# A change to a kernel

A Trainium2 kernel in raw Bass for eight cores. Each change is traced through the code before it is run; then its result is given, and at the end why.

## The inputs

From the reference program:

~~~python
kernel_name = 'mk_xattn_seq_d2_seqx_r8_2a8e5c'
~~~

The reference program's inputs, by name, type and shape, before any split over the cores:

~~~text
x: float32 [128, 64, 128]
ctx_768: float32 [128, 64, 96]
mask_BxS2_if1: int32 [128, 64]
L0_xattn_wq1: float32 [1024, 128]
L0_xattn_wk1: float32 [1024, 128]
L0_xattn_wv1: float32 [1024, 128]
L0_xattn_wo1: float32 [128, 1024]
L0_xattn_bo1: float32 [128]
L0_xattn_wq2: float32 [1024, 128]
L0_xattn_wk2: float32 [1024, 96]
L0_xattn_wv2: float32 [1024, 96]
L0_xattn_wo2: float32 [128, 1024]
L0_xattn_bo2: float32 [128]
L0_xattn_w_geglu: float32 [1024, 128]
L0_xattn_b_geglu: float32 [1024]
L0_xattn_w_ffout: float32 [128, 512]
L0_xattn_b_ffout: float32 [128]
L0_xattn_ln1_g: float32 [128]
L0_xattn_ln1_b: float32 [128]
L0_xattn_ln2_g: float32 [128]
L0_xattn_ln2_b: float32 [128]
L0_xattn_ln3_g: float32 [128]
L0_xattn_ln3_b: float32 [128]
L1_xattn_Wq: float32 [128, 1024]
L1_xattn_Wk: float32 [96, 1024]
L1_xattn_Wv: float32 [96, 1024]
L1_xattn_Wo: float32 [1024, 128]
L1_xattn_gamma: float32 [128]
L1_xattn_beta: float32 [128]
~~~

## The kernel

This version passes the check below. Parts that the changes do not touch are left out, as marked.

~~~python
from contextlib import ExitStack
import numpy as np
import concourse.bass as bass
from concourse import mybir
from concourse.alu_op_type import AluOpType as ALU
F32 = mybir.dt.float32
F32R = mybir.dt.float32r
I32 = mybir.dt.int32
ACT = mybir.ActivationFunctionType
AX_X = mybir.AxisListType.X
NCORES = 8
P = 128
ALL_NB, SEQ, D = 128, 64, 128
NB = ALL_NB // NCORES
CD = 96
BPG = 4
TOK = BPG * SEQ
TPG = TOK // P
NG = NB // BPG
ROWS = NB * SEQ
TILES = ROWS // P
# ... lines 22 to 27 left out
HALF = 512
class Attn:
    def __init__(self, name, first, heads, kw, ctx, scale):
        self.name, self.first, self.heads, self.kw, self.ctx, self.scale = name, first, heads, kw, ctx, scale
        self.narrow = heads == 16
        self.fills = ([0, 1, 2, 3], [4, 5, 6, 7]) if self.narrow else ([0, 1], [2, 3])
        self.wide = heads * SEQ
SELF = Attn("self", 0, 16, D, False, 64 ** -0.5)
CROSS = Attn("cross", NG, 16, CD, True, 64 ** -0.5)
LAST = Attn("last", 2 * NG, 8, CD, True, 128 ** -0.5)
STEPS = range(-2, LAST.first + NG + 2)
NARROW_UNITS = 2 * LAST.first
UNITS = 2 * (LAST.first + NG)
def attn(v):
    for a in (SELF, CROSS, LAST):
        if a.first <= v < a.first + NG:
            return a
    return None
def group(v):
    return v - attn(v).first
def unit_attn(u):
    return attn(u // 2) if 0 <= u < UNITS else None
def narrow(u):
    return 0 <= u < NARROW_UNITS
def scored(v, s):
    if s % 2 or not attn(v):
        return []
    if not attn(v + 1):
        return [2 * v, 2 * v + 1] if s == 0 else []
    return [2 * v + s // 2]
def scores_total(u):
    return 4 * min(u + 1, NARROW_UNITS) + 2 * max(u + 1 - NARROW_UNITS, 0)
def pv_total(u):
    return 4 * (u + 1)
FFN_NORM, END_NORM = 2 * NG, 3 * NG
def norm_slots(m):
# ... lines 64 to 78 stand in the diff
    return f if 0 <= f < NG else None
def fills(v, p):
    return [("query", v + 1, k) for k in attn(v + 1).fills[p]] if attn(v + 1) else []
def turns(u):
# ... lines 83 to 98 stand in the diff
    if f is not None:
        ffn = [("up", f, 0), ("up", f, 1)] if p == 1 else [("ffn_head", f)]
    if late(v):
        uses = q[0:1] + ffn + q[1:2] if p == 1 else val + ffn + q
    else:
        uses = q[2:3] + val[0:1] + ffn + q[3:4] + val[1:2]
# ... lines 105 to 111 left out
NORMED = {}
SPLIT_USES = ("head", "ffn_head", "fold_qk", "fold_last")
BANKS = 4
RING = {}
HIGHS = {}
for _v in STEPS:
    for _s in range(4):
        for _u in second_half(_v, _s) if _s % 2 else first_half(_v, _s):
            RING[_u] = len(RING)
            if _u[0] == "ffn_head" or _u[0] == "head" and attn(_u[1]) is not LAST:
# ... lines 122 to 135 stand in the diff
def matmul3(pe, out, w, v):
    (w_hi, w_lo), (v_hi, v_lo) = w, v
    pe.matmul(out, w_lo, v_hi, start=True, stop=False)
    pe.matmul(out, w_hi, v_lo, start=False, stop=False)
    return pe.matmul(out, w_hi, v_hi, start=False, stop=True)
def wait(eng, sem, value):
    if value > 0:
        eng.wait_ge(sem, value)
VECS = ("L1_xattn_gamma", "L1_xattn_beta", "L0_xattn_bo1", "L0_xattn_bo2", "L0_xattn_b_ffout")
NORM_COLS = ("ln1_g", "ln1_b", "ln2_g", "ln2_b", "ln3_g", "ln3_b")
def build(nc, t, out):
    with ExitStack() as stack:
        def sb(name, shape, dt=F32):
            return stack.enter_context(nc.sbuf_tensor(name, shape, dt))
        def sem(name):
            return stack.enter_context(nc.semaphore(name))
        def hi_lo(name, shape):
            return [sb(f"{name}_{n}", shape, F32R) for n in ("hi", "lo")]
        ps_s = stack.enter_context(nc.psum_tensor("ps_s", [P, 2 * HALF], F32))
        ps_o = stack.enter_context(nc.psum_tensor("ps_o", [P, 2 * HALF], F32))
# ... lines 156 to 164 left out
        xrow = sb("xrow", [P, 2, TPG, D])
# ... lines 166 to 172 left out
        moments = sb("moments", [P, TPG, 2])
        rstd = sb("rstd", [P, TPG])
        varp = sb("varp", [P, TPG])
        eps = sb("eps", [P, TPG])
        carrier = sb("carrier", [P, 1])
        mhalf = sb("mhalf", [P, TPG])
        any_key = sb("any_key", [P, TILES])
        last_eps = sb("last_eps", [P, TILES])
        row_eps = sb("row_eps", [P, TILES])
# ... lines 182 to 186 left out
        orow = sb("orow", [P, 2, TPG, D])
        w_split = {a.name: hi_lo(f"w_{a.name}", [P, 24, P]) for a in (SELF, CROSS)}
        wo_t = {a.name: sb(f"wo_{a.name}", [P, 8, D]) for a in (SELF, CROSS)}
        fold_qk = hi_lo("fold_qk", [P, LAST.heads, CD])
        wg_t = [w[:, 0:8, :] for w in w_split["self"]]
# ... lines 192 to 198 stand in the diff
        def views(buf, *parts):
            found, at = [], 0
            for rows, k, n in parts:
                found.append(buf[0:rows, at:at + k * n].rearrange("p (k n) -> p k n", k=k))
                at += k * n
            return found
        raw_self = raw_a[:, :].rearrange("p (k n) -> p k n", k=24)
# ... lines 206 to 208 left out
        def normed(use):
            if use[0] == "ffn_head":
                return FFN_NORM + use[1]
            return None if attn(use[1]) is LAST else use[1]
        def scale_shift(m):
            at = 2 * (m // NG)
            return norm_cols[:, at:at + 1], norm_cols[:, at + 1:at + 2]
        def out_bias(m):
# ... lines 217 to 224 stand in the diff
        ident_ready, const_ready, mask_step = sem("ident_ready"), sem("const_ready"), sem("mask_step")
        ones_ready = sem("ones_ready")
        self_high, self_low = sem("self_high"), sem("self_low")
        split_high, split_low = sem("split_high"), sem("split_low")
        ring_done, ring_high = sem("ring_done"), sem("ring_high")
        ring_free = [sem(f"ring_free{i}") for i in range(BANKS)]
        scores_done, max_done, shifted, exp_done = sem("scores_done"), sem("max_done"), sem("shifted"), sem("exp_done")
        sum_done, recip_done, prob_ready = sem("sum_done"), sem("recip_done"), sem("prob_ready")
        pv_done, ot_copied = sem("pv_done"), sem("ot_copied")
        half_added, resid_done = sem("half_added"), sem("resid_done")
        stat, var_ready, scaled_ready, rstd_ready = sem("stat"), sem("var_ready"), sem("scaled_ready"), sem("rstd_ready")
        centred, rows_ready, biased = sem("centred"), sem("rows_ready"), sem("biased")
        def ring_bank(use):
            return ps_ring[RING[use] % BANKS]
        def ring_release(use):
            return ring_free[RING[use] % BANKS]
        def ring_filled(eng, use):
            eng.wait_ge(ring_done, RING[use] + 1)
        def ring_empty(eng, use):
            wait(eng, ring_release(use), RING[use] // BANKS)
        def ring_read(eng, uses):
            for bank in range(BANKS):
# ... lines 247 to 252 stand in the diff
            return x[:, g * TPG:(g + 1) * TPG, :]
        def flat(rows):
            return rows.rearrange("p t d -> p (t d)")
        def split_job(job):
            name, c = job
            if name == "ctx":
                part = slice(512 * c, 512 * c + 512)
                return kt[0:CD, part], ct[0][0:CD, part], ct[1][0:CD, part]
            if name == "wg":
                return (w[:, 4 * c:4 * c + 4, :] for w in (wg_raw, *wg_t))
# ... lines 263 to 271 stand in the diff
            if kind == "fold_qk":
                ps = bank[:, 0:4 * CD].rearrange("p (k r) -> p k r", k=4)
                mm = [(ps[:, k, :], wq_last[:, 4 * c + k, :], wk_last[:, 4 * c + k, :]) for k in range(4)]
                return ps, mm, [w[:, 4 * c:4 * c + 4, :] for w in fold_qk]
            ps = bank[0:CD, :].rearrange("p (k r) -> p k r", k=4)
            mm = [(ps[:, k, :], wv_last[:, 4 * c + k, :], wo_last[:, 4 * c + k, :]) for k in range(4)]
            return ps, mm, [w[0:CD, 4 * c:4 * c + 4, :] for w in fold_vo]
        def head_parts(use):
            ps = ring_bank(use)[:, 0:TOK]
# ... lines 281 to 286 left out
        def _(sp):
            xr = t["x"].rearrange("b s d -> (b s) d").rearrange("(t p) d -> p t d", p=P)
            orows = out.rearrange("b s d -> (b s) d").rearrange("(t p) d -> p t d", p=P)
# ... lines 290 to 302 stand in the diff
            sp.wait_ge(scores_done, scores_total(0))
            sp.dma_start(kt[0:CD, :], t["ctx"]).then_inc(ctx_loaded, 16)
            for name, at, rows in (("wq2", 0, P), ("wk2", 8, CD), ("wv2", 16, CD)):
                sp.dma_start(raw_cross[0:rows, at:at + 8, :], chunks(name)).then_inc(cross_loaded, 16)
            sp.wait_ge(scores_done, scores_total(2))
            sp.dma_start(wo_t["cross"][:, :, :], chunks("wo2")).then_inc(wo_loaded, 16)
            for e in range(2):
                sp.dma_start(mask_h[64 * e:64 * e + 64, :, :],
                             t["mask"].rearrange("(t e) s -> e t s", e=2)[e:e + 1].to_broadcast([64, TILES, SEQ]))\
                    .then_inc(mask_loaded, 16)
            sp.dma_start(mask_i, t["mask"].rearrange("(a b) s -> a (b s)", a=1)).then_inc(mask_loaded, 16)
# ... lines 314 to 330 stand in the diff
            for _ in range(WARM_UP):
                pe.matmul(ps_o[:, 0:P], ident[:, :], ident[:, :], start=True, stop=True)
            def head(use):
# ... lines 334 to 341 left out
                if m is not None:
                    pe.wait_ge(rows_ready, m + 1)
                for k in range(TPG):
# ... lines 345 to 355 stand in the diff
                for o, w, v in fold_parts(use)[1]:
                    last = pe.matmul(o, w, v, start=True, stop=True)
                last.then_inc(ring_done, 1)
# ... lines 359 to 365 stand in the diff
                for j in range(2):
                    c = 2 * i + j + (FC if kind == "gate" else 0)
                    last = matmul3(pe, ring_bank(use)[:, j * TOK:(j + 1) * TOK], [w[:, c, :] for w in wg_t],
# ... lines 369 to 380 left out
                last.then_inc(ring_done, 1)
            def queries(use):
                _, v, k = use
# ... lines 384 to 392 stand in the diff
                    ring_read(pe, LAST_FOLDS)
                rows = [f[:, v % 2, :] for f in xt]
                keys = [f[0:CD, tokens(v, 0, BPG)] for f in ct] if a.ctx else rows
# ... lines 396 to 402 stand in the diff
                last.then_inc(ring_done, 1)
            def scores(u):
                v, p = divmod(u, 2)
                a, par = attn(v), v % 2
                if p == 0:
                    ring_read(pe, [k for b in range(2) for k in fills(v - 1, b)])
                if narrow(u):
                    wait(pe, shifted, u)
                    for m in range(4):
                        for e in range(2):
                            for c in range(2):
                                for r in range(2):
                                    part, at = slice(64 * r, 64 * r + 64), (2 * p + e) * SEQ
                                    mm = pe.matmul(ps_s[64 * c:64 * c + 64, r * HALF + (2 * m + e) * SEQ:r * HALF + (2 * m + e + 1) * SEQ],
                                                   qk[part, par, 2 * m + c, at:at + SEQ],
                                                   qk[part, par, 2 * m + c, TOK + at:TOK + at + SEQ], start=True, stop=True)
                                    if (m, e) == (3, 1):
                                        mm.then_inc(scores_done, 1)
                    return
                wait(pe, shifted, max(u - 1, NARROW_UNITS))
                if p == 0:
                    pe.wait_ge(mask_step, MASK_STEPS)
                    pe.wait_ge(ones_ready, min(group(v), 1) + 1)
                for m in range(4):
                    for e in range(2):
                        for c in range(2):
                            b, h, at = 2 * p + e, 2 * m + c, p * HALF + (2 * m + e) * SEQ
                            mm = pe.matmul(ps_s[64 * c:64 * c + 64, at:at + SEQ], yt[0:a.kw + 1, par, b, h * SEQ:(h + 1) * SEQ],
                                           kt[0:a.kw + 1, tokens(v, b, 1)], start=True, stop=True)
                            if (m, e) == (3, 1):
                                mm.then_inc(scores_done, 1)
            def turn(use):
                _, u, h = use
                pe.wait_ge(prob_ready, u + 1)
                ring_empty(pe, use)
                for m in range(4):
                    at = h * HALF + m * P
                    last = pe.transpose(ring_bank(use)[:, m * P:(m + 1) * P], prob[:, u % 2, at:at + P], ident[:, :])
                last.then_inc(ring_done, 1)
            def values(use):
                _, u, h = use
# ... lines 444 to 450 stand in the diff
                if a.ctx:
                    keys = [f[0:CD, tokens(v, 2 * p, 2)] for f in ct]
                else:
# ... lines 454 to 457 left out
            def heads_out(u):
# ... lines 459 to 461 left out
                if narrow(u):
                    wait(pe, ot_copied, u)
                    for j in range(8):
                        for e in range(2):
                            for r in range(2):
                                part, h, at = slice(64 * e, 64 * e + 64), 2 * j + r, r * HALF + j * SEQ
                                mm = pe.matmul(ps_o[64 * r:64 * r + 64, e * HALF + j * SEQ:e * HALF + (j + 1) * SEQ],
                                               vt[part, u % 2, h * 64:(h + 1) * 64], pt[part, u % 2, at:at + SEQ],
                                               start=True, stop=True)
                                if j == 7:
                                    mm.then_inc(pv_done, 1)
                    return
# ... lines 474 to 484 stand in the diff
                                mm.then_inc(pv_done, 1)
            def project(use):
                u = use[1]
                a = unit_attn(u)
                if u in (2 * SELF.first, 2 * CROSS.first):
                    pe.wait_ge(wo_loaded, 16 if a is SELF else 32)
# ... lines 491 to 495 left out
            for v in STEPS:
                f = ffn_group(v)
                for s in range(4):
                    p, u = s // 2, 2 * v + s // 2
                    q, ffn = fills(v, p), p == 1 and f is not None
                    if s % 2 == 0:
# ... lines 502 to 506 left out
                        if late(v):
                            if p == 0 and attn(v + 1) is LAST:
                                head(("head", v + 1))
                            if p == 1:
                                for use in value_uses(u):
                                    values(use)
# ... lines 513 to 520 stand in the diff
                    if late(v):
                        if p == 0:
                            for use in value_uses(u):
# ... lines 524 to 555 left out
        def queries_out(eng, copy, use):
# ... lines 557 to 559 left out
            if a.narrow:
                copy(qk[:, par, k, :], ring_bank(use)[:, :]).then_inc(ring_release(use), 1)
            else:
                copy(yt[0:a.kw, par, :, 2 * k * SEQ:(2 * k + 2) * SEQ].rearrange("p b (h i) -> p b h i", h=2),
                     ring_bank(use)[0:a.kw, :].rearrange("p (h b i) -> p b h i", h=2, b=BPG)).then_inc(ring_release(use), 1)
        def turn_out(eng, copy, use):
            _, u, h = use
            ring_filled(eng, use)
            if u >= 2:
                eng.wait_ge(pv_done, pv_total(u - 2))
            copy(pt[:, u % 2, h * HALF:(h + 1) * HALF], ring_bank(use)[:, :]).then_inc(ring_release(use), 1)
        def values_out(eng, copy, use):
            _, u, h = use
            ring_filled(eng, use)
            if u >= 2:
                eng.wait_ge(pv_done, pv_total(u - 2))
            copy(vt[:, u % 2, h * HALF:(h + 1) * HALF], ring_bank(use)[:, :]).then_inc(ring_release(use), 1)
        @block.scalar
        def _(act):
            def copy(dst, src):
# ... lines 580 to 605 stand in the diff
                a = unit_attn(u)
                act.wait_ge(shifted, u + 1)
                p = prob[:, u % 2, 0:a.wide]
                act.activation(p, p, ACT.Exp, scale=a.scale).then_inc(exp_done, 1)
            def heads_copied(u):
                act.wait_ge(pv_done, pv_total(u))
                if u > 0:
                    ring_filled(act, ("proj", u - 1))
                copy(ot[:, :, :].rearrange("p j (e q) -> p e j q", e=2),
                     ps_o[:, :].rearrange("p (e j q) -> p e j q", e=2, j=8)).then_inc(ot_copied, 1)
            split_self(0)
            split_self(1)
            for v in STEPS:
# ... lines 619 to 624 stand in the diff
                        if use[0] == "query" and on_act(use):
                            queries_out(act, copy, use)
                        elif use[0] == "turn" and on_act(use):
                            turn_out(act, copy, use)
                        elif use[0] == "value":
                            values_out(act, copy, use)
                        elif use[0] == "gate":
# ... lines 632 to 640 stand in the diff
                        split_self(4)
                        split_self(5)
                    if (v, s) in SPLITS:
# ... lines 644 to 648 left out
                        raw, hi, _ = split_job(job)
                        copy(hi, raw).then_inc(split_high, 1)
        @block.vector
        def _(dve):
            def copy(dst, src):
                return dve.tensor_copy(dst, src)
            def low(use):
                ps, (hi, lo) = head_parts(use) if "head" in use[0] else fold_parts(use)[::2]
                m = normed(use) if "head" in use[0] else None
                if m is None:
                    dve.wait_ge(ring_high, HIGHS[use] + 1)
                    dve.tensor_tensor(lo, ps, hi, ALU.subtract).then_inc(ring_release(use), 1)
                    return
                if m == 0:
# ... lines 663 to 674 stand in the diff
                    dve.wait_ge(x_second, 16)
                elif m == 2:
                    dve.wait_ge(x_rest, 16)
                elif m >= END_NORM:
# ... lines 679 to 711 stand in the diff
                u = use[1]
                ring_filled(dve, use)
# ... lines 714 to 734 stand in the diff
                ring_read(dve, [("gate", f, i)])
                ring_filled(dve, use)
                if i == 0 and f > 0:
                    ring_filled(dve, ("down", f - 1))
                for j in range(2):
                    c = 2 * i + j
                    ins = dve.scalar_tensor_tensor(out=hidden[:, c, :], in0=ring_bank(use)[:, j * TOK:(j + 1) * TOK],
                                                   scalar=cols[:, c:c + 1], in1=gate_t[:, c, :], op0=ALU.add, op1=ALU.mult)
                ins.then_inc(ring_release(use), 1)
            def add_down(use):
                f = use[1]
                ring_filled(dve, use)
                dve.wait_ge(biased, FFN_NORM + f + 1)
                xs = flat(rows_of(f))
                dve.tensor_tensor(xs, ring_bank(use)[:, 0:TOK], xs, ALU.add).then_inc(ring_release(use), 1)
            def split_self(n):
                raw, hi, lo = self_split(n)
                dve.wait_ge(self_high, n + 1)
                dve.tensor_tensor(lo, raw, hi, ALU.subtract).then_inc(self_low, 1)
            def mask_rows():
                dve.wait_ge(mask_loaded, 48)
                dve.wait_ge(ctx_loaded, 16)
                dve.tensor_scalar(kt[CD:CD + 1, :], mask_i, 0.0, MASKED, ALU.is_equal, ALU.mult).then_inc(mask_step, 1)
# ... lines 758 to 761 left out
                dve.tensor_scalar(last_eps[:], any_key[:], 0.0, -3e38, ALU.is_equal, ALU.mult).then_inc(mask_step, 1)
                dve.wait_ge(mask_step, 4)
                dve.tensor_scalar(row_eps[:], last_eps[:], 10.0, None, ALU.mult).then_inc(mask_step, 1)
                dve.wait_ge(mask_step, 5)
                dve.tensor_tensor(last_eps[:], row_eps[:], row_eps[:], ALU.subtract).then_inc(mask_step, 1)
                dve.wait_ge(mask_step, 6)
                dve.tensor_scalar(row_eps[:], last_eps[:], EPS, None, ALU.add).then_inc(mask_step, 1)
# ... lines 769 to 781 stand in the diff
                dve.tensor_tensor(p, ps, top.unsqueeze(2).to_broadcast([P, a.heads, SEQ]), ALU.subtract).then_inc(shifted, 1)
            def sums(u):
                p, _, total = heads_of(u, prob)
                dve.wait_ge(exp_done, u + 1)
                dve.tensor_reduce(total, p, AX_X, ALU.add).then_inc(sum_done, 1)
                dve.wait_ge(sum_done, u + 1)
                dve.reciprocal(total, total).then_inc(recip_done, 1)
            dve.memset(mhalf[:], -0.5).then_inc(const_ready, 1)
            dve.memset(eps[:], EPS).then_inc(const_ready, 1)
            for v in STEPS:
                f = ffn_group(v)
                for s in range(4):
                    stats_of, rows_for = STATS_AT.get((v, s)), ROWS_AT.get((v, s))
# ... lines 795 to 811 stand in the diff
                            for w in scored(v, s - 1):
                                sums(w)
# ... lines 814 to 826 left out
                        if stats_of in FFN_NORMS:
                            norm_stats(stats_of)
                        if ffn:
# ... lines 830 to 841 stand in the diff
                        split_self(4)
                        split_self(5)
# ... lines 844 to 846 left out
        def _(pool):
# ... lines 848 to 851 left out
            pool.wait_ge(const_ready, 2)
            def root(m):
# ... lines 854 to 864 stand in the diff
                pool.wait_ge(rows_ready, m + 1)
                xs = rows_of(norm_group(m))
                pool.tensor_tensor(xs, xs, out_bias(m).unsqueeze(1).to_broadcast([P, TPG, D]), ALU.add).then_inc(biased, 1)
            def weigh(u):
# ... lines 869 to 871 left out
                pool.tensor_tensor(p, p, ssum[:, u % 2, 0:a.heads].unsqueeze(2).to_broadcast([P, a.heads, SEQ]),
                                   ALU.mult).then_inc(prob_ready, 1)
            for v in STEPS:
                for s in range(4):
                    if s % 2:
                        for w in scored(v, s - 1):
# ... lines 878 to 883 stand in the diff
                        raw, hi, lo = split_job(SPLITS[(v, s)])
                        pool.wait_ge(split_high, SPLIT_AT[SPLITS[(v, s)]] + 1)
                        pool.tensor_tensor(lo, raw, hi, ALU.subtract).then_inc(split_low, 1)
                    if (v, s) in ONES_AT:
                        k = ONES_AT[(v, s)]
                        pool.wait_ge(scores_done, scores_total(2 * (LAST.first - 2 + k) + 1))
                        pool.wait_ge(biased, v + 3)
                        pool.memset(yt[CD:CD + 1, k, :, 0:LAST.heads * SEQ], 1.0).then_inc(ones_ready, 1)
                        pool.wait_ge(ones_ready, k + 1)
def kernel(**inputs):
    import concourse.bacc as bacc
    from concourse.bass_utils import run_bass_kernel_spmd
    def whole(name):
        return np.asarray(inputs[name])
    def rows_in_chunks(w):
        return w.reshape(-1, P, w.shape[1]).transpose(1, 0, 2).reshape(P, -1)
# ... lines 900 to 906 stand in the diff
        "w_geglu": l0("w_geglu").T, "w_ffout": rows_in_chunks(l0("w_ffout").T), "b_geglu": l0("b_geglu").reshape(-1, P).T,
        "norm_cols": np.stack([l0(n) for n in NORM_COLS], axis=1),
        "vecs": np.broadcast_to(np.concatenate([whole(n) for n in VECS])[None], (P, len(VECS) * D)),
# ... lines 910 to 921 left out
~~~

## The check

Each version is built for the chip and then run in the instruction-level simulator with its race detector on. The run must end, and the outputs must be finite and agree with the reference within bounds. A version can fail by a data race, a semaphore race, a deadlock, NaN or inf, wrong values, a read of memory that it has not written, or a refusal by the build. The simulator fills memory that was never written with NaN and refuses most reads of bytes that still belong to an earlier tile.

## Change 1, to the kernel above

~~~diff
--- before.py
+++ after.py
@@ -64,15 +64,21 @@
     if m < FFN_NORM:
         return (m - 2, 0), (m - 2, 1)
     ready = m - FFN_NORM + CROSS.first + 1 if m < END_NORM else m - END_NORM + LAST.first + 1
-    return (ready, 3), (ready + 1, 0)
-NORMS = range(END_NORM + NG)
+    return (ready, 3), (ready + 1, 0 if m < END_NORM else 1)
+NORMS = range(END_NORM + NG - 1)
+TAIL_NORMS = range(END_NORM + NG - 1, END_NORM + NG + 1)
+LAST_STEP = LAST.first + NG - 1
 FFN_NORMS = range(FFN_NORM, END_NORM)
 STATS_AT = {norm_slots(m)[0]: m for m in NORMS}
 ROWS_AT = {norm_slots(m)[1]: m for m in NORMS}
 ONES_AT = {(LAST.first - 1, 2): 0, (LAST.first, 2): 1}
 BIAS_AT = {(0, 0): 0, (0, 1): 1} | {(m - 2, 2): m for m in range(2, END_NORM)}
 def norm_group(m):
-    return m % NG
+    return NG - 1 if m in TAIL_NORMS else m % NG
+def norm_tiles(m):
+    return range(m - TAIL_NORMS[0], m - TAIL_NORMS[0] + 1) if m in TAIL_NORMS else range(TPG)
+def stats_total(m):
+    return sum(len(norm_tiles(k)) + 1 for k in range(m)) + len(norm_tiles(m))
 FOLDS = {(4, 0): [("fold_qk", 0), ("fold_qk", 1)], (5, 0): [("fold_last", 0), ("fold_last", 1)]}
 def ffn_group(v):
     f = v - CROSS.first - 2
@@ -83,16 +89,20 @@
     return [("turn", u, h) for h in range(2 if narrow(u) else 1)] if unit_attn(u) else []
 def late(v):
     return attn(v + 1) is LAST or attn(v) is LAST
+def turned(v, s):
+    u = 2 * v + s // 2
+    return [u - 1] + ([u] if (v, s) == (LAST_STEP, 2) else []) if u < UNITS else []
 def value_uses(u):
     return [("value", u, h) for h in range(2)] if unit_attn(u) else []
 def first_half(v, s):
     p, u, f = s // 2, 2 * v + s // 2, ffn_group(v)
+    turn = [use for w in turned(v, s) for use in turns(w)]
     uses = [("gate", f, 0), ("gate", f, 1)] if p == 1 and f is not None else []
     if late(v):
         if p == 0 and attn(v + 1) is LAST:
             uses.append(("head", v + 1))
-        return uses + (value_uses(u) if p == 1 else []) + turns(u - 1)
-    return uses + fills(v, p)[0:2] + turns(u - 1) + FOLDS.get((v, s), [])
+        return uses + (value_uses(u) if p == 1 else []) + turn
+    return uses + fills(v, p)[0:2] + turn + FOLDS.get((v, s), [])
 def second_half(v, s):
     p, u, f = s // 2, 2 * v + s // 2, ffn_group(v)
     q, val, ffn = fills(v, p), value_uses(u), []
@@ -122,14 +132,16 @@
                 NORMED[_u] = len(NORMED)
             if _u[0] in SPLIT_USES:
                 HIGHS[_u] = len(HIGHS)
-SELF_SPLITS = [("q", 0), ("k", 0), ("q", 1), ("k", 1), ("v", 0), ("v", 1)]
+SELF_SPLITS, QK_SPLITS = 6, 4
 SPLITS = {(0, 3): ("ctx", 0), (1, 0): ("ctx", 1), (1, 1): ("q", 0), (1, 2): ("k", 0), (1, 3): ("q", 1), (2, 0): ("k", 1),
           (2, 1): ("v", 0), (2, 3): ("v", 1), (3, 1): ("wg", 0), (3, 2): ("wg", 1)}
 SPLIT_AT = {job: n for n, job in enumerate(SPLITS.values())}
 PART = {"q": 0, "k": 8, "v": 16}
 def on_act(use):
     if use[0] == "query":
-        return use[2] % 2 == 0 or (attn(use[1]).narrow and use[1] > 0)
+        if attn(use[1]) is LAST:
+            return use[2] == 0 or use[2] == 2 and ffn_group(use[1] - 1) is None
+        return use[2] % 2 == 0 or use[1] > 0
     if use[0] == "turn":
         return not narrow(use[1]) or use[2] == 0
     return use[0] == "value"
@@ -192,7 +204,6 @@
         fold_vo = [w[:, 8:16, :] for w in w_split["self"]]
         wf_t = sb("wf_t", [P, FC, P])
         norm_cols = sb("norm_cols", [P, len(NORM_COLS)])
-        turned = sb("turned", [P, TOK])
         vecs = sb("vecs", [P, len(VECS), D])
         cols = sb("cols", [P, 2 * FC])
         raw_a, raw_b = sb("raw_a", [P, 24 * P]), sb("raw_b", [P, 24 * P])
@@ -217,8 +228,8 @@
             return vecs[:, 2 + m // NG, :]
         x_first, x_second, x_rest = sem("x_first"), sem("x_second"), sem("x_rest")
         cols_loaded, vecs_loaded, mask_loaded, ctx_loaded = sem("cols_loaded"), sem("vecs_loaded"), sem("mask_loaded"), sem("ctx_loaded")
-        low_done = sem("low_done")
-        self_loaded = [sem(f"self_loaded{i}") for i in range(3)]
+        scaled = sem("scaled")
+        self_loaded = [sem(f"self_loaded{i}") for i in range(QK_SPLITS + 1)]
         wo_loaded, cross_loaded = sem("wo_loaded"), sem("cross_loaded")
         last_loaded, ffn_loaded = sem("last_loaded"), sem("ffn_loaded")
         out_sent = [sem("out_sent0"), sem("out_sent1")]
@@ -247,6 +258,8 @@
                 found = [RING[u] // BANKS for u in uses if RING[u] % BANKS == bank]
                 if found:
                     eng.wait_ge(ring_free[bank], max(found) + 1)
+        def last_bank(u):
+            return ps_s if u == UNITS - 1 else ps_o
         def tokens(v, batch, n):
             return slice(group(v) * TOK + batch * SEQ, group(v) * TOK + (batch + n) * SEQ)
         def rows_of(g):
@@ -263,9 +276,7 @@
             at, rows = PART[name] + 4 * c, P if name == "q" else CD
             return (w[0:rows, at:at + 4, :] for w in (raw_cross, *w_split["cross"]))
         def self_split(n):
-            name, c = SELF_SPLITS[n]
-            at = PART[name] + 4 * c
-            return (w[:, at:at + 4, :] for w in (raw_self, *w_split["self"]))
+            return (w[:, 4 * n:4 * n + 4, :] for w in (raw_self, *w_split["self"]))
         def fold_parts(use):
             kind, c = use
             bank = ring_bank(use)
@@ -290,13 +301,13 @@
             def chunks(name, c=0, n=8):
                 return t[name].rearrange("p (k n) -> p k n", k=8)[:, c:c + n, :]
             sp.dma_start(rows_of(0), xr[:, 0:TPG, :]).then_inc(x_first, 16)
-            for c in range(2):
-                for name, at in (("wq1", 0), ("wk1", 8)):
-                    sp.dma_start(raw_self[:, at + 4 * c:at + 4 * c + 4, :], chunks(name, 4 * c, 4)).then_inc(self_loaded[c], 16)
-                if c == 0:
+            for n in range(QK_SPLITS):
+                at = slice(4 * n, 4 * n + 4)
+                sp.dma_start(raw_self[:, at, :], t["wqk1"].rearrange("p (k n) -> p k n", k=16)[:, at, :]).then_inc(self_loaded[n], 16)
+                if n == 0:
                     sp.dma_start(norm_cols[:, :], t["norm_cols"]).then_inc(cols_loaded, 16)
             sp.dma_start(rows_of(1), xr[:, TPG:2 * TPG, :]).then_inc(x_second, 16)
-            sp.dma_start(raw_self[:, 16:24, :], chunks("wv1")).then_inc(self_loaded[2], 16)
+            sp.dma_start(raw_self[:, 16:24, :], chunks("wv1")).then_inc(self_loaded[QK_SPLITS], 16)
             sp.dma_start(x[:, 2 * TPG:TILES, :], xr[:, 2 * TPG:TILES, :]).then_inc(x_rest, 16)
             sp.dma_start(flat(vecs[:]), t["vecs"]).then_inc(vecs_loaded, 16)
             sp.dma_start(wo_t["self"][:, :, :], chunks("wo1")).then_inc(wo_loaded, 16)
@@ -314,17 +325,19 @@
             sp.dma_start(cols[:, :], t["b_geglu"]).then_inc(ffn_loaded, 16)
             sp.dma_start(wf_t[:, :, :], t["w_ffout"].rearrange("p (k n) -> p k n", k=FC)).then_inc(ffn_loaded, 16)
             sp.wait_ge(scores_done, scores_total(4))
-            sp.wait_ge(self_low, len(SELF_SPLITS))
+            sp.wait_ge(self_low, SELF_SPLITS)
             for dst, name in ((wq_last, "wq3"), (wk_last, "wk3"), (wv_last, "wv3")):
                 sp.dma_start(dst, chunks(name)).then_inc(last_loaded, 16)
             sp.wait_ge(split_low, SPLIT_AT[("v", 1)] + 1)
             for dst, name in ((wg_raw, "w_geglu"), (wo_last, "wo3")):
                 sp.dma_start(dst, chunks(name)).then_inc(last_loaded, 16)
-            for g in range(NG):
-                sp.wait_ge(rows_ready, END_NORM + g + 1)
-                sp.dma_start(orows[:, g * TPG:(g + 1) * TPG, :], orow[:, g % 2, :, :]).then_inc(out_sent[g % 2], 16)
+            for m in (*NORMS[END_NORM:], *TAIL_NORMS):
+                g, tiles = norm_group(m), norm_tiles(m)
+                sp.wait_ge(rows_ready, m + 1)
+                sp.dma_start(orows[:, g * TPG + tiles[0]:g * TPG + tiles[-1] + 1, :], orow[:, g % 2, tiles[0]:tiles[-1] + 1, :])\
+                    .then_inc(out_sent[g % 2], 16)
             for p in range(2):
-                sp.wait_ge(out_sent[p], 16 * (NG // 2))
+                sp.wait_ge(out_sent[p], 16 * (NG // 2 + p))
         @block.tensor
         def _(pe):
             pe.wait_ge(ident_ready, 2)
@@ -345,11 +358,6 @@
                     src = xrow[:, m % 2, k, :] if m is not None else x[:, group(use[1]) * TPG + k, :]
                     last = pe.transpose(ring_bank(use)[:, k * P:(k + 1) * P], src, ident[:, :])
                 last.then_inc(ring_done, 1)
-            def head_split(use):
-                if normed(use) is None:
-                    ring_read(pe, [use])
-                else:
-                    pe.wait_ge(low_done, NORMED[use] + 1)
             def fold(use):
                 pe.wait_ge(last_loaded, 16 * 5)
                 ring_empty(pe, use)
@@ -359,7 +367,7 @@
             def gate_or_up(use):
                 kind, f, i = use
                 if kind == "gate":
-                    head_split(("ffn_head", f))
+                    ring_read(pe, [("ffn_head", f)])
                     if f == 0:
                         pe.wait_ge(split_low, SPLIT_AT[("wg", 1)] + 1)
                 ring_empty(pe, use)
@@ -384,9 +392,9 @@
                 a = attn(v)
                 ring_empty(pe, use)
                 if k == 0:
-                    head_split(("head", v))
-                if v == SELF.first and k in (0, 4):
-                    pe.wait_ge(self_low, 2 if k == 0 else 4)
+                    ring_read(pe, [("head", v)])
+                if v == SELF.first and k % 2 == 0:
+                    pe.wait_ge(self_low, k // 2 + 1)
                 if v == CROSS.first and k == 0:
                     pe.wait_ge(split_low, SPLIT_AT[("k", 1)] + 1)
                 if v == LAST.first and k == 0:
@@ -396,7 +404,7 @@
                 for j in range(2):
                     if a.narrow:
                         of, width = (keys, a.kw) if j else (rows, P)
-                        w, tall = [w[0:width, 8 * j + k, :] for w in w_split[a.name]], P
+                        w, tall = [w[0:width, 2 * k + j if a is SELF else 8 * j + k, :] for w in w_split[a.name]], P
                     else:
                         of, w, tall = rows, [w[:, 2 * k + j, :] for w in fold_qk], a.kw
                     last = matmul3(pe, ring_bank(use)[0:tall, j * TOK:(j + 1) * TOK], w, of)
@@ -444,7 +452,7 @@
                 v, p = divmod(u, 2)
                 a = attn(v)
                 if u == 2 * SELF.first and h == 0:
-                    pe.wait_ge(self_low, len(SELF_SPLITS))
+                    pe.wait_ge(self_low, SELF_SPLITS)
                 if u == 2 * CROSS.first and h == 0:
                     pe.wait_ge(split_low, SPLIT_AT[("v", 1)] + 1)
                 ring_empty(pe, use)
@@ -474,11 +482,13 @@
                 pe.wait_ge(ot_copied, NARROW_UNITS)
                 if p == 0:
                     wait(pe, resid_done, group(v))
+                if u == UNITS - 1:
+                    pe.wait_ge(shifted, UNITS)
                 for m in range(4):
                     for e in range(2):
                         for c in range(2):
                             part, h, at = slice(64 * e, 64 * e + 64), 2 * m + c, (2 * m + c) * SEQ
-                            mm = pe.matmul(ps_o[64 * c:64 * c + 64, e * HALF + p * D:e * HALF + (p + 1) * D],
+                            mm = pe.matmul(last_bank(u)[64 * c:64 * c + 64, e * HALF + p * D:e * HALF + (p + 1) * D],
                                            pt[part, u % 2, at:at + SEQ], vt[part, u % 2, h * D:(h + 1) * D],
                                            start=(m == 0), stop=(m == 3))
                             if m == 3:
@@ -513,8 +523,9 @@
                         else:
                             for use in q[0:2]:
                                 queries(use)
-                        for use in turns(u - 1):
-                            turn(use)
+                        for w in turned(v, s):
+                            for use in turns(w):
+                                turn(use)
                         for use in FOLDS.get((v, s), []):
                             fold(use)
                         continue
@@ -580,26 +591,25 @@
                 return act.activation(dst, src, ACT.Copy)
             def high(use):
                 ps, (hi, _) = head_parts(use) if "head" in use[0] else fold_parts(use)[::2]
-                if "head" in use[0] and normed(use) is not None:
-                    ring_read(act, [use])
-                    copy(hi, turned[:]).then_inc(ring_high, 1)
-                    return
-                ring_filled(act, use)
+                if use in NORMED:
+                    act.wait_ge(scaled, NORMED[use] + 1)
+                else:
+                    ring_filled(act, use)
                 copy(hi, ps).then_inc(ring_high, 1)
             def gates(use):
                 _, f, i = use
+                ring_filled(act, use)
                 if i == 0 and f == 0:
                     act.wait_ge(ffn_loaded, 32)
                 if i == 0 and f > 0:
                     ring_read(act, [("up", f - 1, 0), ("up", f - 1, 1)])
-                ring_filled(act, use)
                 for j in range(2):
                     c = 2 * i + j
                     ins = act.activation(gate_t[:, c, :], ring_bank(use)[:, j * TOK:(j + 1) * TOK], ACT.Gelu,
                                          bias=cols[:, FC + c:FC + c + 1])
                 ins.then_inc(ring_release(use), 1)
             def split_self(n):
-                act.wait_ge(self_loaded[n // 2], 32 if n < 4 else 16)
+                act.wait_ge(self_loaded[min(n, QK_SPLITS)], 16)
                 raw, hi, _ = self_split(n)
                 copy(hi, raw).then_inc(self_high, 1)
             def exps(u):
@@ -619,6 +629,7 @@
                 f = ffn_group(v)
                 for s in range(4):
                     u = 2 * v + s // 2
+                    gated = s >= 2 and f is not None and not late(v)
                     if s % 2 == 0 and narrow(u - 2):
                         heads_copied(u - 2)
                     for use in second_half(v, s) if s % 2 else first_half(v, s):
@@ -632,9 +643,12 @@
                             gates(use)
                         elif use[0] in SPLIT_USES:
                             high(use)
-                    for w in scored(v, s):
-                        exps(w)
-                    if (v, s) == (-1, 0):
+                        if use == ("value", u, 0) and gated and s == 3:
+                            exps(u)
+                    if not gated:
+                        for w in scored(v, s):
+                            exps(w)
+                    if (v, s) == (-2, 3):
                         split_self(2)
                         split_self(3)
                     if (v, s) == (-1, 1):
@@ -663,12 +677,11 @@
                     dve.wait_ge(cols_loaded, 16)
                 ring_filled(dve, use)
                 scale, shift = scale_shift(m)
-                dve.tensor_scalar(turned[:], ps, scale, shift, ALU.mult, ALU.add).then_inc(ring_release(use), 1)
-                dve.wait_ge(ring_release(use), RING[use] // BANKS + 1)
+                dve.tensor_scalar(ps, ps, scale, shift, ALU.mult, ALU.add).then_inc(scaled, 1)
                 dve.wait_ge(ring_high, HIGHS[use] + 1)
-                dve.tensor_tensor(lo, turned[:], hi, ALU.subtract).then_inc(low_done, 1)
+                dve.tensor_tensor(lo, ps, hi, ALU.subtract).then_inc(ring_release(use), 1)
             def norm_stats(m):
-                rows = rows_of(norm_group(m)) if m < END_NORM else orow[:, m % 2, :, :]
+                rows = rows_of(norm_group(m)) if m < END_NORM else orow[:, norm_group(m) % 2, :, :]
                 if m == 0:
                     dve.wait_ge(x_first, 16)
                 elif m == 1:
@@ -679,33 +692,35 @@
                     dve.wait_ge(resid_done, m - END_NORM + 1)
                 elif m >= NG:
                     ring_read(dve, [("proj", 2 * (m - NG)), ("proj", 2 * (m - NG) + 1)])
-                for k in range(TPG):
+                for k in norm_tiles(m):
                     dve.bn_stats(stats[:, k, :], rows[:, k, :]).then_inc(stat, 1)
-                dve.wait_ge(stat, (TPG + 1) * m + TPG)
+                dve.wait_ge(stat, stats_total(m))
                 dve.memset(carrier[:], 0.0).then_inc(stat, 1)
-                for k in range(TPG):
+                for k in norm_tiles(m):
                     ins = dve.bn_aggr(moments[:, k, :], stats[:, k, :])
                 ins.then_inc(var_ready, 1)
             def norm_rows(m):
-                src = rows_of(norm_group(m)) if m < END_NORM else orow[:, m % 2, :, :]
-                dst = xrow[:, m % 2, :, :] if m < END_NORM else src
-                if 2 <= m < END_NORM:
+                src, dst = rows_of(norm_group(m)), xrow[:, m % 2, :, :]
+                if m >= 2:
                     ring_filled(dve, ("head", m - 2) if m - 2 < FFN_NORM else ("ffn_head", m - 2 - FFN_NORM))
                 dve.wait_ge(var_ready, m + 1)
-                if m < END_NORM:
-                    dve.wait_ge(rstd_ready, m + 1)
-                    for k in range(TPG):
-                        ins = dve.tensor_scalar(dst[:, k, :], src[:, k, :], moments[:, k, 0:1], rstd[:, k:k + 1], ALU.subtract, ALU.mult)
-                    ins.then_inc(rows_ready, 1)
-                    return
+                dve.wait_ge(rstd_ready, m + 1)
                 for k in range(TPG):
-                    ins = dve.scalar_tensor_tensor(out=dst[:, k, :], in0=src[:, k, :], scalar=moments[:, k, 0:1], in1=vecs[:, 0, :],
+                    ins = dve.tensor_scalar(dst[:, k, :], src[:, k, :], moments[:, k, 0:1], rstd[:, k:k + 1], ALU.subtract, ALU.mult)
+                ins.then_inc(rows_ready, 1)
+            def centre(m):
+                rows = orow[:, norm_group(m) % 2, :, :]
+                dve.wait_ge(var_ready, m + 1)
+                for k in norm_tiles(m):
+                    ins = dve.scalar_tensor_tensor(out=rows[:, k, :], in0=rows[:, k, :], scalar=moments[:, k, 0:1], in1=vecs[:, 0, :],
                                                    op0=ALU.subtract, op1=ALU.mult)
                 ins.then_inc(centred, 1)
+            def scale_out(m):
+                rows = orow[:, norm_group(m) % 2, :, :]
                 dve.wait_ge(centred, m - END_NORM + 1)
                 dve.wait_ge(rstd_ready, m + 1)
-                for k in range(TPG):
-                    ins = dve.scalar_tensor_tensor(out=dst[:, k, :], in0=dst[:, k, :], scalar=rstd[:, k:k + 1], in1=vecs[:, 1, :],
+                for k in norm_tiles(m):
+                    ins = dve.scalar_tensor_tensor(out=rows[:, k, :], in0=rows[:, k, :], scalar=rstd[:, k:k + 1], in1=vecs[:, 1, :],
                                                    op0=ALU.mult, op1=ALU.add)
                 ins.then_inc(rows_ready, 1)
             def residual(use):
@@ -714,21 +729,22 @@
                 dve.wait_ge(biased, u // 2 + 1)
                 xs = x[:, 2 * group(u // 2) + u % 2, :]
                 dve.tensor_tensor(xs, ring_bank(use)[:, 0:D], xs, ALU.add).then_inc(ring_release(use), 1)
-            def last_residual(v):
-                g = group(v)
-                dve.wait_ge(pv_done, pv_total(2 * v + 1))
+            def last_residual(v, tiles):
+                g, n = group(v), len(tiles)
+                dve.wait_ge(pv_done, pv_total(2 * v + tiles[-1]))
                 ring_read(dve, [("down", g)])
                 wait(dve, out_sent[g % 2], 16 * (g // 2))
+                at = tiles[0] * D
                 for c in range(2):
                     for e in range(2):
                         rows = slice(64 * e, 64 * e + 64)
-                        dst = flat(orow[rows, g % 2, :, :])
-                        ins = dve.tensor_tensor(dst, ps_o[64 * c:64 * c + 64, e * HALF:e * HALF + TPG * D],
-                                                dst if c else flat(x[rows, g * TPG:(g + 1) * TPG, :]), ALU.add)
+                        dst = flat(orow[rows, g % 2, tiles[0]:tiles[0] + n, :])
+                        ins = dve.tensor_tensor(dst, last_bank(2 * v + tiles[-1] if n < TPG else 2 * v)[64 * c:64 * c + 64, e * HALF + at:e * HALF + at + n * D],
+                                                dst if c else flat(x[rows, g * TPG + tiles[0]:g * TPG + tiles[0] + n, :]), ALU.add)
                         if c == 0:
                             ins.then_inc(half_added, 1)
                     if c == 0:
-                        dve.wait_ge(half_added, 2 * g + 2)
+                        dve.wait_ge(half_added, 2 * (g + 1 if n == TPG else NG + tiles[0]))
                 ins.then_inc(resid_done, 1)
             def products(use):
                 _, f, i = use
@@ -769,13 +785,15 @@
             def heads_of(u, buf):
                 a = unit_attn(u)
                 return buf[:, u % 2, 0:a.wide].rearrange("p (q j) -> p q j", j=SEQ), smax[:, u % 2, 0:a.heads], ssum[:, u % 2, 0:a.heads]
-            def shift(u):
+            def shift(u, between=()):
                 a = unit_attn(u)
                 p, top, _ = heads_of(u, prob)
                 ps = ps_s[:, :] if a.narrow else ps_s[:, u % 2 * HALF:(u % 2 + 1) * HALF]
                 ps = ps.rearrange("p (q j) -> p q j", j=SEQ)
                 dve.wait_ge(scores_done, scores_total(u))
                 dve.tensor_reduce(top, ps, AX_X, ALU.max).then_inc(max_done, 1)
+                for use in between:
+                    low(use)
                 dve.wait_ge(max_done, u + 1)
                 if u >= 2:
                     ring_filled(dve, turns(u - 2)[-1])
@@ -795,17 +813,26 @@
                     if s % 2 == 0:
                         if rows_for in FFN_NORMS:
                             norm_rows(rows_for)
+                        heads = [use for use in first_half(v, s) if use[0] == "head"]
                         for w in scored(v, s):
-                            shift(w)
+                            shift(w, heads)
                         for use in first_half(v, s):
                             if use[0] == "query" and not on_act(use):
                                 queries_out(dve, copy, use)
                             elif use[0] == "turn" and not on_act(use):
                                 turn_out(dve, copy, use)
-                            elif use[0] in SPLIT_USES:
+                            elif use[0] in ("fold_qk", "fold_last"):
                                 low(use)
                         if s == 2 and attn(v - 1) is LAST:
-                            last_residual(v - 1)
+                            if v <= LAST_STEP:
+                                last_residual(v - 1, range(TPG))
+                            else:
+                                for m in TAIL_NORMS:
+                                    last_residual(v - 1, norm_tiles(m))
+                                    norm_stats(m)
+                                    centre(m)
+                                for m in TAIL_NORMS:
+                                    scale_out(m)
                     else:
                         ffn = s == 3 and f is not None
                         if not ffn:
@@ -830,12 +857,15 @@
                             add_down(("down", f))
                     if stats_of is not None and stats_of not in FFN_NORMS:
                         norm_stats(stats_of)
-                    if rows_for is not None and rows_for not in FFN_NORMS:
+                    if rows_for is not None and rows_for < FFN_NORM:
                         norm_rows(rows_for)
+                    if rows_for is not None and rows_for >= END_NORM:
+                        centre(rows_for)
+                        scale_out(rows_for)
                     if (v, s) == (-2, 1):
                         split_self(0)
+                    if (v, s) == (-2, 3):
                         split_self(1)
-                    if (v, s) == (-1, 0):
                         split_self(2)
                         split_self(3)
                     if (v, s) == (-1, 1):
@@ -854,11 +884,11 @@
                 pool.wait_ge(var_ready, m + 1)
                 if m == END_NORM:
                     pool.wait_ge(mask_step, MASK_STEPS)
-                g = norm_group(m)
-                e = eps[:] if m < END_NORM else row_eps[:, g * TPG:(g + 1) * TPG]
-                pool.tensor_tensor(varp[:], moments[:, :, 1], e, ALU.add).then_inc(scaled_ready, 1)
+                g, cut = norm_group(m), slice(norm_tiles(m)[0], norm_tiles(m)[-1] + 1)
+                e = eps[:, cut] if m < END_NORM else row_eps[:, g * TPG + cut.start:g * TPG + cut.stop]
+                pool.tensor_tensor(varp[:, cut], moments[:, cut, 1], e, ALU.add).then_inc(scaled_ready, 1)
                 pool.wait_ge(scaled_ready, m + 1)
-                pool.tensor_tensor(rstd[:], varp[:], mhalf[:], ALU.pow).then_inc(rstd_ready, 1)
+                pool.tensor_tensor(rstd[:, cut], varp[:, cut], mhalf[:, cut], ALU.pow).then_inc(rstd_ready, 1)
             def add_bias(m):
                 if m == 0:
                     pool.wait_ge(vecs_loaded, 16)
@@ -878,6 +908,9 @@
                             weigh(w)
                     if (v, s) in STATS_AT:
                         root(STATS_AT[(v, s)])
+                    if (v, s) == (LAST_STEP + 1, 2):
+                        for m in TAIL_NORMS:
+                            root(m)
                     if (v, s) in BIAS_AT:
                         add_bias(BIAS_AT[(v, s)])
                     if (v, s) in SPLITS:
@@ -900,7 +933,7 @@
     l0 = lambda name: whole(f"L0_xattn_{name}")
     l1 = lambda name: whole(f"L1_xattn_{name}")
     weights = {
-        "wq1": l0("wq1").T, "wk1": l0("wk1").T, "wv1": l0("wv1").T, "wo1": rows_in_chunks(l0("wo1").T),
+        "wqk1": np.stack([l0(n).T.reshape(D, 8, P) for n in ("wq1", "wk1")], axis=2).reshape(D, -1), "wv1": l0("wv1").T, "wo1": rows_in_chunks(l0("wo1").T),
         "wq2": l0("wq2").T, "wk2": l0("wk2").T, "wv2": l0("wv2").T, "wo2": rows_in_chunks(l0("wo2").T),
         "wq3": rows_in_chunks(l1("Wq").T), "wk3": rows_in_chunks(l1("Wk").T), "wv3": rows_in_chunks(l1("Wv").T),
         "wo3": rows_in_chunks(l1("Wo")),
~~~

### Trace

1. The diff, hunk by hunk.
- Norm tables: END norms move rows to slot (ready+1, 1); group 3's END norm becomes norms 15 and 16, one tile each; `stats_total`, `norm_tiles`.
- `turned(v, s)`: which units are transposed in each first half; `first_half` and the PE loop use it.
- `SELF_SPLITS`, `QK_SPLITS`, `on_act`: the copy engine for LAST queries.
- The buffer `turned` goes; semaphore `low_done` becomes `scaled`; five `self_loaded`.
- `last_bank`: unit 23 accumulates in `ps_s`.
- `self_split`, SP loads, `wqk1` host layout, self weight index `2 * k + j`.
- SP stores: five, on `out_sent`.
- PE: `head_split` becomes `ring_read`; new wait on `shifted`.
- ACT: `high` reads the ring bank after `scaled`; `gated` delays an exp; splits 2 and 3 earlier.
- DVE: `low` scales in place in PSUM; `centre`/`scale_out`; tiled `last_residual`; `shift(u, between)`.
- Pool: `root` by tile, with a tail at (12, 2).

2. Constants: NG=4, TPG=2, FFN_NORM=8, END_NORM=12, LAST.first=8, UNITS=24, LAST_STEP=11, steps -2..13. NORMS=0..14, TAIL_NORMS=15,16. Norm 12 has stats at (9,3), rows at (10,1); norm 14 has (11,3), (12,1). The last FFN norm, 11, has (8,3), (9,0). No slot collides and norm order is kept.

3. Do the `stat` counts hold? Norms 0..14 add 3 each. `stats_total(14)` = 42+2 = 44. `stats_total(15)` = 45+1 = 46. Norm 15 adds 2, so `stats_total(16)` = 47+1 = 48. All match the increments on DVE.

4. `moments`, `varp` and `rstd` are single buffers. Can norm 15 overwrite what norm 14 needs? `scale_out(14)` at (12,1) waits `rstd_ready` 15, so Pool has finished reading `moments` for 14; bn_aggr for 15 follows on the in-order DVE. Pool writes `rstd[:, 0:1]` only after `var_ready` 16, an increment of an instruction behind `scale_out(14)`. Root 15 touches column 0 and norm 16's aggregate writes column 1, so they are disjoint. `scaled_ready` and `rstd_ready` step once per norm. `row_eps` uses 6:7 then 7:8. Closed.

5. Tail residual. For norm 15, tiles [0]: `pv_done` >= pv_total(22) = 92, `last_bank(22)` = `ps_o`, columns e*512+0..127. For norm 16: pv_total(23) = 96, `last_bank(23)` = `ps_s`, columns e*512+128..255, which is where PE writes with p=1. Full groups use 0, 1, 2 only, all in `ps_o`. `half_added`: 2, 4, 6, then 2*(4+0) = 8 and 2*(4+1) = 10, equal to the increments. `resid_done` reaches 4 and 5; `norm_stats` waits m-11 = 4 and 5.

6. Can PE writing unit 23 meet a DVE access of the same bank? DVE reads `ps_o` for unit 22 while PE writes `ps_s`, so the banks differ. The last scores in `ps_s` are consumed when `shifted` is 24, and PE waits `shifted, UNITS`. DVE reads `ps_s` only after all 96 increments. Row halves e=0 and e=1 go to different banks, as the Trainium skill's PSUM page requires of row tiles. Each `start` clears bits in its own bank and quadrants; the (e, c) groups use separate ones. Closed.

7. Output stores: `rows_ready` waits are 13..17; increments are 12 from `norm_rows` and 5 from `scale_out`. `centred` waits 1..5 match. Final waits are `out_sent[0]` 32 (groups 0, 2) and `out_sent[1]` 48 (group 1 and two tail stores). DVE's wait of 16 on `out_sent[1]` for group 3 precedes both `scale_out` calls on which the tail stores depend, so only group 1's store can meet it.

8. `turned`: at (11,2), u=23 gives [22, 23]; at (12,0), u=24 gives []. Turn 23 appears once. Is its `prob_ready` 24 reachable? `scored(11, 0)` = [22, 23], so both shifts occur at (11,0), sums and weigh at (11,1). `turn_out(23)` waits pv_total(21), whose heads_out follows turn 21 from (11,0); the exact slot is left out. `shift(23)` waits for turn 21 being filled, issued at (11,0) too. `heads_out(22)` waits `resid_done` 3, produced at DVE (11,2) from unit 21. No cycle in the printed lines.

9. In-place scaling: `dve.tensor_scalar(ps, ps, ...)` is fp32 in PSUM with SBUF pointer scalars, a write width the PSUM page allows. ACT reads after `scaled` = NORMED+1; DVE subtracts after `ring_high`, which ACT raises after waiting `scaled`, so the same-engine read-after-write is covered by the chain. The final subtract has one PSUM and one SBUF tensor. The bank is released only then, so PE cannot refill early. PE's `ring_read` on the head now implies both hi and lo. `xt` reuse: `scaled` follows `ring_filled` of the head, the same ordering behind older PE reads. `use in NORMED` selects exactly the non-LAST heads and ffn heads.

10. `shift(w, heads)`: could a head be lowered twice or never? First-half heads exist at (7..10, 0); `scored` there has one unit. At v=11, two units but heads is empty. DVE then waits `ring_high` before raising `shifted`; ACT issues `high` ahead of `exps(w)`. Its earlier `heads_copied(12)` at (7,0) needs PE work depending on turn 12 from (6,2), not on this shift. The head's x rows come from `add_down` one step earlier. No cycle.

11. `gated` holds only for v=6, s=2,3 (v=7 is late). `exps(13)` moves after `("value", 13, 0)` in (6,3), where u=13: once, not lost. The ring ahead of that value is gates, queries and turns; its own bank needs an ACT query. Nothing printed there needs `exp_done` 14. DVE's place for sums in the ffn branch is left out.

12. `on_act`: LAST query 2 moves to DVE for v=8..10, and stays on ACT for v=11. Both engines test the same function in the printed loops; the DVE second-half branch is left out, though query 3 already went through it.

13. Self weights: `wqk1` stacks to (128, 8, 2, 128), so chunk 2k is q and 2k+1 is k, as `2 * k + j` reads. Query k needs chunks up to 2k+1 <= 15, in split k//2; the wait is `k // 2 + 1`. Splits 4 and 5 are chunks 16..23, loaded under `self_loaded[4]`. ACT and DVE both run 0..5 in order. `wg_t` reuses chunks 0..7 from step 3, after the self queries issued by (2,3).

14. No fault was found. The riskiest access is unit 23's accumulation in `ps_s`, closed by `pe.wait_ge(shifted, UNITS)`; next is the PSUM in-place scale, closed by `scaled` and `ring_high`. The residual risk is a cycle through unprinted ordering on DVE or PE. The forecast is a pass.

Verdict before the run: it passes the check (chance of passing: 86 in 100).

### Result

The version passed the check. It also gave the right result on a Trainium2 chip.

## Why change 1 passed

A near version failed with a data race:

~~~text
PsumBankConflict: PSUM bank conflict (core 0): DVE READ(ps_o) and the earlier PE WRITE(ps_o) both use PSUM bank 2, partitions 0-31, and nothing orders them: the earlier instruction is PE instruction #2375 and engine DVE is only synchronized with PE instructions through #2362.
Prior Instruction I-2998 :  PE Matmult out=[dt.float32@ps_o_set+128:[[1024, 64], [1, 128]]] in=[dt.float32@vt_set+1792:[[2048, 64], [1, 128]], dt.float32@pt_set+1408:[[2048, 64], [1, 64]]] start_tensor_calc=False stop_tensor_calc=True tile_size=(64, 64) tile_position=(0, 0)  update:S[pv_done]++1
[cut]
~~~

From that version to this one:

~~~diff
--- before.py
+++ after.py
@@ -259,4 +259,6 @@
                 if found:
                     eng.wait_ge(ring_free[bank], max(found) + 1)
+        def last_bank(u):
+            return ps_s if u == UNITS - 1 else ps_o
         def tokens(v, batch, n):
             return slice(group(v) * TOK + batch * SEQ, group(v) * TOK + (batch + n) * SEQ)
@@ -481,9 +483,11 @@
                 if p == 0:
                     wait(pe, resid_done, group(v))
+                if u == UNITS - 1:
+                    pe.wait_ge(shifted, UNITS)
                 for m in range(4):
                     for e in range(2):
                         for c in range(2):
                             part, h, at = slice(64 * e, 64 * e + 64), 2 * m + c, (2 * m + c) * SEQ
-                            mm = pe.matmul(ps_o[64 * c:64 * c + 64, e * HALF + p * D:e * HALF + (p + 1) * D],
+                            mm = pe.matmul(last_bank(u)[64 * c:64 * c + 64, e * HALF + p * D:e * HALF + (p + 1) * D],
                                            pt[part, u % 2, at:at + SEQ], vt[part, u % 2, h * D:(h + 1) * D],
                                            start=(m == 0), stop=(m == 3))
@@ -736,5 +740,5 @@
                         rows = slice(64 * e, 64 * e + 64)
                         dst = flat(orow[rows, g % 2, tiles[0]:tiles[0] + n, :])
-                        ins = dve.tensor_tensor(dst, ps_o[64 * c:64 * c + 64, e * HALF + at:e * HALF + at + n * D],
+                        ins = dve.tensor_tensor(dst, last_bank(2 * v + tiles[-1] if n < TPG else 2 * v)[64 * c:64 * c + 64, e * HALF + at:e * HALF + at + n * D],
                                                 dst if c else flat(x[rows, g * TPG + tiles[0]:g * TPG + tiles[0] + n, :]), ALU.add)
                         if c == 0:
~~~

The weakest place is the split tail of the last group. `last_residual` for tile 0 starts at `pv_total(22)` = 92, while PE may still be working on unit 23. The near version put both units in `ps_o`, tile 1 at `p * D`, so only the columns differed.

The message shows that collision. The PE write is at `ps_o_set+128` with `vt_set+1792` and `pt_set+1408`, which decode to unit 23's slot (`u % 2` = 1), head 6, m = 3. DVE reads `ps_o` in bank 2 and is synchronised only through #2362. #2375 is the thirteenth instruction after it, as (m, e, c) = (3, 0, 0) is the thirteenth matmul of a unit. So #2362 is likely unit 22's last matmul.

The deciding rule, from the message and the PSUM page of the Trainium skill, is that two engines need an order per bank and quadrant, even on disjoint columns.

`return ps_s if u == UNITS - 1 else ps_o` removes the shared bank. `pe.wait_ge(shifted, UNITS)` keeps PE out of `ps_s` until `shift(23)` has read the last scores. The DVE read uses the same `last_bank` and waits for 96. That removing the `shifted` wait alone would fail is not run.

The trace in hindsight. The forecast was right. Step 6 decided it, with step 5's bank and count for each tile: `ps_o` at 92, `ps_s` at 96. The near version's conflict is exactly the case that step 6 raises and closes.



Steps 8, 11 and 12 rested partly on left-out lines: the slot of `heads_out(21)`, the place of the DVE sums in the ffn branch, and the DVE second-half copy of queries. The pass shows that none of these deadlocks or races in the simulator, and the chip run gave the right result.

To carry over. When a consumer's read of PSUM is split so that it starts before a later matmul group finishes, check that the later group writes another bank or quadrant, not just other columns, or that the two are ordered. If it borrows a bank, check the wait on that bank's last reader.
